# Feed-forward stage: granularity of the running absolute-maximum reduction over gated activations on the vector engine, with its semaphore counts

A Trainium2 kernel in raw Bass, reviewed for correctness before it was run.

## The reference

~~~python
import numpy as np
import jax
import jax.numpy as jnp
def _softmax(x, axis=-1):
    return jax.nn.softmax(x, axis=axis)
def _gelu(x):
    return jax.nn.gelu(x, approximate=True)
def _silu(x):
    return jax.nn.silu(x)
def _sigmoid(x):
    return jax.nn.sigmoid(x)
def _layernorm(x, axis=-1, eps=1e-05):
    m = jnp.mean(x, axis=axis, keepdims=True)
    v = jnp.var(x, axis=axis, keepdims=True)
    return (x - m) / jnp.sqrt(v + eps)
def _scatter_add(tgt, idx, src, axis=0):
    return tgt.at[idx].add(src)
def _segment_sum(src, seg, n):
    return jax.ops.segment_sum(src, seg, n)
kernel_name = 'mk_vit_tower_d1_tok_img1024_r4_6ee2b9'
def setup_inputs(seed: int=0):
    np.random.seed(seed)
    _w = jnp.asarray
    def _rec_inputs():
        import jax
        import jax.numpy as jnp
        _rk = jax.random.key(seed)
        x = -0.00016672 + 0.999947 * jax.random.normal(jax.random.fold_in(_rk, 1), (64, 3, 112, 112), jnp.float32)
        return x
    x = _rec_inputs()
    def _L0_tok_setup():
        import jax, jax.numpy as jnp
        import numpy as np
        P = 16
        Q_EPS = 1e-05
        def _rms_norm(x):
            return x * jax.lax.rsqrt(jnp.mean(x * x, axis=-1, keepdims=True) + 1e-06)
        def _act_quant(x):
            scale = 127.0 / jnp.clip(jnp.max(jnp.abs(x), axis=-1, keepdims=True), Q_EPS, None)
            return jnp.clip(jnp.round(x * scale), -128.0, 127.0) / scale
        def _weight_quant(w):
            scale = 1.0 / jnp.clip(jnp.mean(jnp.abs(w)), Q_EPS, None)
            return jnp.clip(jnp.round(w * scale), -1.0, 1.0) / scale
        key = jax.random.key(seed)
        k1, k2, k3, k4 = jax.random.split(key, 4)
        B, C, H, W = (64, 3, 96, 96)
        D = 256
        Din = P * P * C
        return {'x': jax.random.normal(k1, (B, C, H, W), jnp.float32), 'weight': jax.random.normal(k2, (D, Din), jnp.float32) * 0.02, 'class_token': jax.random.normal(k3, (1, 1, D), jnp.float32), 'pos_embedding': jax.random.normal(k4, (1, 1, D), jnp.float32)}
    _L0_tok_all = _L0_tok_setup()
    _L0_tok_in = {k: v for k, v in _L0_tok_all.items() if k in ('weight', 'class_token', 'pos_embedding')}
    del _L0_tok_all
    def _L0_attn_setup():
        import jax, jax.numpy as jnp
        import numpy as np
        WINDOWS = (128, 256, 512)
        NUM_HEADS = 16
        DIM = 256
        LN_EPS = 1e-05
        def _layer_norm(x, g, b):
            mu = jnp.mean(x, axis=-1, keepdims=True)
            var = jnp.mean(jnp.square(x - mu), axis=-1, keepdims=True)
            return (x - mu) * jax.lax.rsqrt(var + LN_EPS) * g + b
        def _scale_attention(x, L, ws, Wq, bq, Wk, bk, Wv, bv, Wo, bo, g, beta):
            B, _, D = x.shape
            H = NUM_HEADS
            hd = D // H
            pad = -L % ws
            xp = jnp.pad(x, ((0, 0), (0, pad), (0, 0)))
            Lp = L + pad
            def proj(W, b):
                y = xp @ W.T + b
                return y.reshape(B, Lp, H, hd).transpose(0, 2, 1, 3)
            q = proj(Wq, bq)
            k = proj(Wk, bk)
            v = proj(Wv, bv)
            scores = jnp.einsum('bhqd,bhkd->bhqk', q, k) * jnp.sqrt(jnp.float32(hd))
            causal = jnp.triu(jnp.ones((Lp, Lp), dtype=bool), k=1)
            scores = jnp.where(causal, -jnp.inf, scores)
            m = jnp.max(scores, axis=-1, keepdims=True)
            e = jnp.exp(scores - m)
            e = jnp.where(causal, 0.0, e)
            w = e / (jnp.sum(e, axis=-1, keepdims=True) + 1e-06)
            out = jnp.einsum('bhqk,bhkd->bhqd', w, v)
            out = out.transpose(0, 2, 1, 3).reshape(B, Lp, D)
            out = out @ Wo.T + bo
            out = _layer_norm(out, g, beta)
            return out[:, :L]
        key = jax.random.key(seed)
        ks = jax.random.split(key, 8)
        D, S = (DIM, len(WINDOWS))
        w = lambda k, shape: (0.02 * jax.random.normal(k, shape)).astype(jnp.float32)
        return {'x': jax.random.normal(ks[0], (1, 128, D), dtype=jnp.float32), 'Wq': w(ks[1], (S, D, D)), 'bq': jnp.zeros((S, D), jnp.float32), 'Wk': w(ks[2], (S, D, D)), 'bk': jnp.zeros((S, D), jnp.float32), 'Wv': w(ks[3], (S, D, D)), 'bv': jnp.zeros((S, D), jnp.float32), 'Wo': w(ks[4], (S, D, D)), 'bo': jnp.zeros((S, D), jnp.float32), 'ln_g': jnp.ones((S, D), jnp.float32), 'ln_b': jnp.zeros((S, D), jnp.float32), 'Wout': w(ks[5], (D, S * D)), 'bout': jnp.zeros((D,), jnp.float32), 'ln2_g': jnp.ones((D,), jnp.float32), 'ln2_b': jnp.zeros((D,), jnp.float32)}
    _L0_attn_all = _L0_attn_setup()
    _L0_attn_in = {k: v for k, v in _L0_attn_all.items() if k in ('Wq', 'bq', 'Wk', 'bk', 'Wv', 'bv', 'Wo', 'bo', 'ln_g', 'ln_b', 'Wout', 'bout', 'ln2_g', 'ln2_b')}
    del _L0_attn_all
    def _L0_ffn_setup():
        import jax, jax.numpy as jnp
        import numpy as np
        QMAX = 127.0
        def _ste_round(v):
            return v + jax.lax.stop_gradient(jnp.round(v) - v)
        def _act_fake_quant(x, clip_factor):
            scale = jax.nn.sigmoid(clip_factor) * jnp.max(jnp.abs(x)) / QMAX
            return jnp.clip(_ste_round(x / scale), -QMAX - 1.0, QMAX) * scale
        def _weight_fake_quant(w):
            scale = jnp.max(jnp.abs(w), axis=1, keepdims=True) / QMAX
            return jnp.clip(_ste_round(w / scale), -QMAX - 1.0, QMAX) * scale
        key = jax.random.key(seed)
        k1, k2, k3, k4 = jax.random.split(key, 4)
        B, S, H, I = (8, 2048, 256, 704)
        return {'x': jax.random.normal(k1, (B, S, H), dtype=jnp.float32), 'clip_x': jnp.full((1,), 4.0, dtype=jnp.float32), 'clip_down': jnp.full((1,), 4.0, dtype=jnp.float32), 'w_gate': jax.random.normal(k2, (I, H), dtype=jnp.float32) * 0.02, 'w_up': jax.random.normal(k3, (I, H), dtype=jnp.float32) * 0.02, 'w_down': jax.random.normal(k4, (H, I), dtype=jnp.float32) * 0.02}
    _L0_ffn_all = _L0_ffn_setup()
    _L0_ffn_in = {k: v for k, v in _L0_ffn_all.items() if k in ('clip_x', 'clip_down', 'w_gate', 'w_up', 'w_down')}
    del _L0_ffn_all
    return {'x': x, 'L0_tok_weight': _L0_tok_in['weight'], 'L0_tok_class_token': _L0_tok_in['class_token'], 'L0_tok_pos_embedding': _L0_tok_in['pos_embedding'], 'L0_attn_Wq': _L0_attn_in['Wq'], 'L0_attn_bq': _L0_attn_in['bq'], 'L0_attn_Wk': _L0_attn_in['Wk'], 'L0_attn_bk': _L0_attn_in['bk'], 'L0_attn_Wv': _L0_attn_in['Wv'], 'L0_attn_bv': _L0_attn_in['bv'], 'L0_attn_Wo': _L0_attn_in['Wo'], 'L0_attn_bo': _L0_attn_in['bo'], 'L0_attn_ln_g': _L0_attn_in['ln_g'], 'L0_attn_ln_b': _L0_attn_in['ln_b'], 'L0_attn_Wout': _L0_attn_in['Wout'], 'L0_attn_bout': _L0_attn_in['bout'], 'L0_attn_ln2_g': _L0_attn_in['ln2_g'], 'L0_attn_ln2_b': _L0_attn_in['ln2_b'], 'L0_ffn_clip_x': _L0_ffn_in['clip_x'], 'L0_ffn_clip_down': _L0_ffn_in['clip_down'], 'L0_ffn_w_gate': _L0_ffn_in['w_gate'], 'L0_ffn_w_up': _L0_ffn_in['w_up'], 'L0_ffn_w_down': _L0_ffn_in['w_down']}
def reference(x, L0_tok_weight, L0_tok_class_token, L0_tok_pos_embedding, L0_attn_Wq, L0_attn_bq, L0_attn_Wk, L0_attn_bk, L0_attn_Wv, L0_attn_bv, L0_attn_Wo, L0_attn_bo, L0_attn_ln_g, L0_attn_ln_b, L0_attn_Wout, L0_attn_bout, L0_attn_ln2_g, L0_attn_ln2_b, L0_ffn_clip_x, L0_ffn_clip_down, L0_ffn_w_gate, L0_ffn_w_up, L0_ffn_w_down):
    import jax
    import jax.numpy as jnp
    def _L0_tok_ref(x, weight, class_token, pos_embedding):
        import jax, jax.numpy as jnp
        import numpy as np
        P = 16
        Q_EPS = 1e-05
        def _rms_norm(x):
            return x * jax.lax.rsqrt(jnp.mean(x * x, axis=-1, keepdims=True) + 1e-06)
        def _act_quant(x):
            scale = 127.0 / jnp.clip(jnp.max(jnp.abs(x), axis=-1, keepdims=True), Q_EPS, None)
            return jnp.clip(jnp.round(x * scale), -128.0, 127.0) / scale
        def _weight_quant(w):
            scale = 1.0 / jnp.clip(jnp.mean(jnp.abs(w)), Q_EPS, None)
            return jnp.clip(jnp.round(w * scale), -1.0, 1.0) / scale
        B, C, H, W = x.shape
        h, w = (H // P, W // P)
        patches = x.reshape(B, C, h, P, w, P).transpose(0, 2, 4, 3, 5, 1).reshape(B, h * w, P * P * C)
        xn = _rms_norm(patches)
        xq = xn + jax.lax.stop_gradient(_act_quant(xn) - xn)
        wq = weight + jax.lax.stop_gradient(_weight_quant(weight) - weight)
        proj = jnp.einsum('bnd,od->bno', xq, wq)
        cls = jnp.broadcast_to(class_token, (B, 1, proj.shape[-1]))
        out = jnp.concatenate([cls, proj], axis=1) + pos_embedding
        return out
    def _L0_attn_ref(x, Wq, bq, Wk, bk, Wv, bv, Wo, bo, ln_g, ln_b, Wout, bout, ln2_g, ln2_b):
        import jax, jax.numpy as jnp
        import numpy as np
        WINDOWS = (128, 256, 512)
        NUM_HEADS = 16
        DIM = 256
        LN_EPS = 1e-05
        def _layer_norm(x, g, b):
            mu = jnp.mean(x, axis=-1, keepdims=True)
            var = jnp.mean(jnp.square(x - mu), axis=-1, keepdims=True)
            return (x - mu) * jax.lax.rsqrt(var + LN_EPS) * g + b
        def _scale_attention(x, L, ws, Wq, bq, Wk, bk, Wv, bv, Wo, bo, g, beta):
            B, _, D = x.shape
            H = NUM_HEADS
            hd = D // H
            pad = -L % ws
            xp = jnp.pad(x, ((0, 0), (0, pad), (0, 0)))
            Lp = L + pad
            def proj(W, b):
                y = xp @ W.T + b
                return y.reshape(B, Lp, H, hd).transpose(0, 2, 1, 3)
            q = proj(Wq, bq)
            k = proj(Wk, bk)
            v = proj(Wv, bv)
            scores = jnp.einsum('bhqd,bhkd->bhqk', q, k) * jnp.sqrt(jnp.float32(hd))
            causal = jnp.triu(jnp.ones((Lp, Lp), dtype=bool), k=1)
            scores = jnp.where(causal, -jnp.inf, scores)
            m = jnp.max(scores, axis=-1, keepdims=True)
            e = jnp.exp(scores - m)
            e = jnp.where(causal, 0.0, e)
            w = e / (jnp.sum(e, axis=-1, keepdims=True) + 1e-06)
            out = jnp.einsum('bhqk,bhkd->bhqd', w, v)
            out = out.transpose(0, 2, 1, 3).reshape(B, Lp, D)
            out = out @ Wo.T + bo
            out = _layer_norm(out, g, beta)
            return out[:, :L]
        B, L, D = x.shape
        outs = []
        for i, ws in enumerate(WINDOWS):
            outs.append(_scale_attention(x, L, ws, Wq[i], bq[i], Wk[i], bk[i], Wv[i], bv[i], Wo[i], bo[i], ln_g[i], ln_b[i]))
        multi = jnp.concatenate(outs, axis=-1)
        out = multi @ Wout.T + bout
        out = _layer_norm(out, ln2_g, ln2_b)
        return out
    def _L0_ffn_ref(x, clip_x, clip_down, w_gate, w_up, w_down):
        import jax, jax.numpy as jnp
        import numpy as np
        QMAX = 127.0
        def _ste_round(v):
            return v + jax.lax.stop_gradient(jnp.round(v) - v)
        def _act_fake_quant(x, clip_factor):
            scale = jax.nn.sigmoid(clip_factor) * jnp.max(jnp.abs(x)) / QMAX
            return jnp.clip(_ste_round(x / scale), -QMAX - 1.0, QMAX) * scale
        def _weight_fake_quant(w):
            scale = jnp.max(jnp.abs(w), axis=1, keepdims=True) / QMAX
            return jnp.clip(_ste_round(w / scale), -QMAX - 1.0, QMAX) * scale
        xq = _act_fake_quant(x, clip_x[0])
        gate = jnp.einsum('bsh,ih->bsi', xq, _weight_fake_quant(w_gate))
        up = jnp.einsum('bsh,ih->bsi', xq, _weight_fake_quant(w_up))
        h = _act_fake_quant(jax.nn.silu(gate) * up, clip_down[0])
        return jnp.einsum('bsi,hi->bsh', h, _weight_fake_quant(w_down))
    h = _L0_tok_ref(x, L0_tok_weight, L0_tok_class_token, L0_tok_pos_embedding)
    h = h + _L0_attn_ref(_layernorm(h, axis=-1), L0_attn_Wq, L0_attn_bq, L0_attn_Wk, L0_attn_bk, L0_attn_Wv, L0_attn_bv, L0_attn_Wo, L0_attn_bo, L0_attn_ln_g, L0_attn_ln_b, L0_attn_Wout, L0_attn_bout, L0_attn_ln2_g, L0_attn_ln2_b)
    h = h + _L0_ffn_ref(_layernorm(h, axis=-1), L0_ffn_clip_x, L0_ffn_clip_down, L0_ffn_w_gate, L0_ffn_w_up, L0_ffn_w_down)
    return h
_drawn_inputs = setup_inputs
def setup_inputs(seed=0):
    import zlib
    import numpy as np
    out = dict(_drawn_inputs(seed))
    spreads = {'L0_attn_bq': (0.0, 0.657),
     'L0_attn_bk': (0.0, 0.8),
     'L0_attn_bv': (0.0, 0.1),
     'L0_attn_bo': (0.0, 0.1),
     'L0_attn_ln_g': (1.0, 0.2),
     'L0_attn_ln_b': (0.0, 0.1),
     'L0_attn_bout': (0.0, 0.1),
     'L0_attn_ln2_g': (1.0, 0.2),
     'L0_attn_ln2_b': (0.0, 0.1)}
    factors = {'L0_ffn_w_gate': 3.356, 'L0_ffn_w_up': 2.844, 'L0_ffn_w_down': 3.073}
    for name, (base, spread) in spreads.items():
        noise = np.random.default_rng([zlib.crc32(name.encode()), seed]).standard_normal(out[name].shape)
        drawn = base * np.exp(spread * noise) if base else spread * noise
        out[name] = jnp.asarray(drawn.astype(out[name].dtype))
    for name, factor in factors.items():
        out[name] = (out[name] * factor).astype(out[name].dtype)
    return out
~~~

## The kernel before

This version passed the check below.

Parts that the change does not touch are left out, as marked.

~~~python
import math
from contextlib import ExitStack
import numpy as np
import concourse.bass as bass
from concourse import mybir
F32 = mybir.dt.float32
F32R = mybir.dt.float32r
BF16 = mybir.dt.bfloat16
I8 = mybir.dt.int8
ALU = mybir.AluOpType
ACT = mybir.ActivationFunctionType
AX = mybir.AxisListType
RMAX = bass.bass_isa.ReduceOp.max
RADD = bass.bass_isa.ReduceOp.add
B, CH, IMG, PS = 64, 3, 112, 16
NPATCH = (IMG // PS) ** 2
L = NPATCH + 1
DIN = PS * PS * CH
D = 256
H, HD = 16, 16
NS = 3
I = 704
P = 128
ROWB = 64
GB = 8
GROUPS = B // GB
PAIRS = GB // 2
NPAIR = B // 2
GT = GB * L
KC = D // P
PC = DIN // P
FC = (I + P - 1) // P
FR = I - (FC - 1) * P
HC = H // KC
HR = HC // 2
HP = H // 2
U = NS * PAIRS
MAGIC = 1.5 * 2.0 ** 23
QMAX = 127.0
Q_EPS, RMS_EPS, LN_EPS, SM_EPS = 1e-5, 1e-6, 1e-5, 1e-6
MASKED = -1e30
V = NS * PAIRS
QB = 4
QH = 4
S = NS * GB // QB
LQ = L // 2
KBD = 4
NBANK = 4
OB = 2 * NS * P
NBIAS = OB + NS * D + D
ZB = NS * D
YB = ZB + NS * 2 * D
ROUND = 100
AT = {
# ... lines 55 to 80 left out
    "dve": {
# ... lines 82 to 85 left out
        "norm_x": (81, 84, 90, 100,),
        "max": (114, 118, 126, 128, 138, 143, 149, 156, 169, 176, 182, 193,),
        "soft": (116, 119, 127, 130, 140, 147, 154, 161, 171, 177, 183, 202,),
        "sum": (122, 131, 134, 135, 144, 158, 164, 172, 174, 187, 191, 211,),
# ... lines 90 to 108 left out
def engine_order(engine):
    timed = []
    for kind, ticks in AT[engine].items():
        for n, tick in enumerate(ticks):
            args = ARGS[kind](n) if kind in ARGS else (n,)
            timed.append((tick % ROUND, (kind, *args, -(tick // ROUND))))
    return [step for _, step in sorted(timed)]
ARGS = {
    "k": lambda n: (n // KC, n % KC), "q": lambda n: (n // KC, n % KC),
}
USES_BANK = ("turn_q", "embed", "turn_x", "k", "q", "v", "turn_p", "heads", "project")
GU_CHUNKS = 2 * FC // 3
def round_parts(engine):
    body = engine_order(engine)
    def exists(step, i):
        m = i + step[-1]
        if step[0] in ("sums", "shift", "turn_q") and m >= GROUPS:
            return PAIRS * (m - GROUPS) + step[1] < (GU_CHUNKS + KC if step[0] == "sums" else GU_CHUNKS)
        return 0 <= m < GROUPS
    part = lambda i: [s for s in body if exists(s, i)]
    return [(0, part(0), 1), (1, part(1), 1), (2, body, GROUPS - 2)] + [(i, part(i), 1) for i in range(GROUPS, GROUPS + 4)]
def bank_plan():
    def fills(steps):
        return [(s, a) for s in steps if s[0] in USES_BANK for a in range(2 if s[0] == "turn_p" else 1)]
    order = fills(engine_order("pe"))
    place = {(s[:-1], a): (n % NBANK, n // NBANK, s[-1]) for n, (s, a) in enumerate(order)}
    per_round = [sum(b == p[0] for p in place.values()) for b in range(NBANK)]
    plans, counted, last = [], [0] * NBANK, [None] * NBANK
    for i, steps, rounds in round_parts("pe"):
        used = fills(steps)
        ends = [([None] + [(s, a) for s, a in used if place[s[:-1], a][0] == b])[-1] for b in range(NBANK)]
        if rounds > 1:
            assert ends == last and used == order and counted == [i * c for c in per_round], (ends, last, counted)
        plan, had = {}, [(*s, -1) if s else None for s in last]
        for s, a in used:
            b, n, _ = place[s[:-1], a]
# ... lines 145 to 149 left out
        if rounds > 1:
            counted = [(i + rounds) * c for c in per_round]
        last = [e if e else l for e, l in zip(ends, last)]
    return place, per_round, plans
def layer(nc, x, tok_w, cls, pos, wq, wk, wv, wo, bq, bk, brow, ln_g, ln_b, wout, ln2_g, ln2_b,
# ... lines 155 to 160 left out
    def sb(where, name, shape, dt=F32):
        return where.enter_context(nc.sbuf_tensor(name, shape, dt))
    def sem(name):
        return stack.enter_context(nc.semaphore(name))
# ... lines 165 to 197 left out
    ps_s = stack.enter_context(nc.psum_tensor("ps_s", [P, 2, 2, 512], F32))
    ps_w = stack.enter_context(nc.psum_tensor("ps_w", [P, NBANK, 512], F32))
# ... lines 200 to 242 left out
    SMALL = 16 * 12
# ... lines 244 to 250 left out
    with nc.Block() as block:
# ... lines 252 to 305 left out
        def _(dve):
# ... lines 307 to 315 left out
            dve.wait_ge(loads["tok"], 16)
            nc.vector.tensor_reduce(tok_sum[:, 0:KC], tok_st[:], AX.X, ALU.add,
                                    apply_absolute_value=True).then_inc(tok_chain, 1)
            dve.wait_ge(tok_chain, 1)
            nc.vector.tensor_tensor(tok_sum[:, 2:3], tok_sum[:, 0:1], tok_sum[:, 1:2], ALU.add).then_inc(tok_chain, 1)
            dve.wait_ge(tok_mean, 1)
            nc.vector.tensor_scalar(tok_unit[:], turn_bank(NS)[:, 0:1], 1.0 / (D * DIN), Q_EPS,
                                    ALU.mult, ALU.max).then_inc(tok_chain, 1)
            dve.wait_ge(tok_chain, 3)
            nc.vector.reciprocal(tok_sum[:, 0:1], tok_unit[:]).then_inc(tok_chain, 1)
# ... lines 326 to 329 left out
            dve.wait_ge(tok_chain, 6)
            nc.vector.tensor_scalar(tok_q[:], tok_st[:], -1.0, None, ALU.max).then_inc(tok_chain, 1)
            dve.wait_ge(loads["ident"], 16)
            nc.vector.tensor_copy(id16[:], id32[:]).then_inc(tok_chain, 1)
# ... lines 334 to 353 left out
            dve.wait_ge(loads["wo"], 16)
            nc.vector.tensor_reduce(o_mean[:], st_o[:], AX.X, ALU.add)
            dve.drain()
            nc.vector.tensor_scalar(o_mean[:], o_mean[:], 1.0 / D, None, ALU.mult)
# ... lines 358 to 361 left out
            ob = brow_st[:, OB:OB + NS * D].rearrange("p (s n) -> p s n", s=NS)
            nc.vector.tensor_reduce(b_mean[:], ob, AX.X, ALU.add)
            dve.drain()
            nc.vector.tensor_scalar(b_mean[:], b_mean[:], 1.0 / D, None, ALU.mult)
# ... lines 366 to 390 left out
        def _(pe):
            pe.wait_ge(tok_ones, 1)
            pe.wait_ge(tok_chain, 2)
            nc.tensor.matmul(turn_bank(NS)[:, 0:1], ones32[:], tok_sum[:, 2:3], start=True, stop=True).then_inc(tok_mean, 1)
            pe.wait_ge(loads["small"], SMALL)
            pe.wait_ge(loads["wout"], 16)
# ... lines 397 to 424 left out
            for s in range(NS):
                for kk in range(KC):
                    n = s * KC + kk
                    mm = nc.tensor.matmul(turn_bank(NS)[:, n:n + 1], brow_s[:, ZB + 2 * s * D + kk * P:][:, 0:P], one_row[:, 0:1],
                                          start=True, stop=True)
            mm.then_inc(bo_turned, 1)
            pe.wait_ge(y_row, 1)
            nc.tensor.matmul(ps_w[:, 1, 0:D], one_row[:], brow_s[:, YB:], start=True, stop=True).then_inc(y_row, 1)
            pe.wait_ge(bo_copied, 1)
            for s in range(NS):
                dst = ps_w[0:1, 0, s * D:(s + 1) * D] if s < 2 else turn_bank(NS)[0:1, D:]
                for kk in range(KC):
                    n = s * KC + kk
# ... lines 438 to 445 left out
    ln1 = sb(att, "ln1", [P, PAIRS, 12])
    xf = sb(att, "xf", [P, KC, GT])
    xh = sb(att, "xh", [P, KC, GT], F32R)
    xl = sb(att, "xl", [P, KC, GT], F32R)
    qT = sb(att, "qT", [P, 2, KC, GT])
    kT = sb(att, "kT", [P, 2, KC, GT])
    k_bd = sb(att, "k_bd", [P, KBD, KC, HR, 2 * L])
    v_bd = sb(att, "v_bd", [P, 2, QB, HP, 2 * HD])
# ... lines 454 to 514 left out
    AHEAD = 6
# ... lines 516 to 572 left out
    HALVES = ((0, 0), (ROWB, 1))
    WIDTH = (LQ, L)
    def ffn_chunk(m, p):
        if not isinstance(m, int) or m < GROUPS:
            return None
        return PAIRS * (m - GROUPS) + p
    def ffn_parts(c):
        if c < 4:
            e, f = c // 2, 3 * (c % 2)
            w, rows = (w_gate, w_up)[e], P if c % 2 == 0 else FR
            return ((slice(0, P), slice(0, 2 * D), w[f * P:(f + 2) * P].rearrange("(f p) n -> p f n", p=P)),
                    (slice(0, rows), slice(2 * D, 3 * D), w[(f + 2) * P:(f + 2) * P + rows]))
# ... lines 585 to 592 left out
    with nc.Block() as block:
        @block.sync
        def _(sp):
            def do(step, part):
                kind, m = step[0], part.group(step)
                if kind == "sums":
# ... lines 599 to 601 left out
                    if c is not None:
                        for rows, cols, w in ffn_parts(c):
                            dst = x_in[rows, p % 2, cols]
                            if len(w.shape) == 3:
                                dst = dst.rearrange("p (f n) -> p f n", f=2)
# ... lines 607 to 611 left out
            for b in (0, 1):
                sp.wait_ge(x_loaded[b], 64 * GROUPS + 96)
        @block.scalar
        def _(act):
            def do(step, part):
# ... lines 617 to 625 left out
                if kind == "shift" and ffn_chunk(m, step[1]) is not None:
                    p, c = step[1], ffn_chunk(m, step[1])
                    act.wait_ge(w_inv, c + 1)
                    act.wait_ge(xq_ready, PAIRS * m + p)
                    act.wait_ge(xh_ready, PAIRS * GROUPS)
                    for n, cols in ffn_tiles(c):
                        last = nc.scalar.activation(x_t[:, cols], x_in[:, p % 2, cols], ACT.Identity, scale=winv[:, n:n + 1], bias=magic[:])
                    last.then_inc(shifted, 1)
                elif kind == "shift":
# ... lines 635 to 640 left out
                if kind == "turn_q":
# ... lines 642 to 645 left out
                    if c is not None:
                        w_ps = ps_w[:, bank, 0:PC * P // 2].bitcast(BF16)
                        if c < 4:
                            dst = wgT[:, c // 2, 3 * (c % 2):3 * (c % 2) + 3].rearrange("p f k t -> p (f k t)")
                        else:
                            dst, w_ps = wdT[:, :, (c - 4) * P:(c - 3) * P], w_ps.rearrange("p (f t) -> p f t", f=FC)
                        nc.scalar.copy(dst, w_ps).then_inc(xqT_ready, 1)
# ... lines 653 to 668 left out
                if kind == "k":
# ... lines 670 to 672 left out
                    act.wait_ge(kbd_ready, V * m + (0, -PAIRS, PAIRS)[w] + AHEAD)
                    nc.scalar.activation(kT[:, w % 2, c], ps_w[:, bank, 0:GT], ACT.Identity,
                                         bias=kbias[:, w * KC + c:w * KC + c + 1]).then_inc(k_ready, 1)
                if kind == "q":
# ... lines 677 to 679 left out
                    act.wait_ge(scores_ready, U * m + (0, -PAIRS, PAIRS)[w] + AHEAD)
                    nc.scalar.activation(qT[:, w % 2, c], ps_w[:, bank, 0:GT], ACT.Identity, scale=4.0,
                                         bias=qbias[:, w * KC + c:w * KC + c + 1]).then_inc(q_ready, 1)
                if kind == "v":
# ... lines 684 to 723 left out
        def _(pool):
            def do(step, part):
                kind, m = step[0], part.group(step)
                if kind == "mix2":
# ... lines 728 to 731 left out
                    pool.wait_ge(var_epsf, n + 1)
                    nc.gpsimd.tensor_tensor(rstd3[:, bass.ds(n, 1)], ln3[:, p, 14:15], neg_half[:, 0:1], ALU.pow).then_inc(rf_ready, 1)
                if kind == "sums" and ffn_chunk(m, step[1]) is None:
                    p = step[1]
# ... lines 736 to 743 left out
                if kind == "turn_x":
                    p = step[1]
                    pool.wait_ge(xf_ready, PAIRS * m + p + 1)
                    cols = slice(2 * p * L, (2 * p + 2) * L)
                    nc.gpsimd.tensor_tensor(xl[:, :, cols], xf[:, :, cols], xh[:, :, cols].bitcast(F32), ALU.subtract).then_inc(xl_ready, 1)
                    pool.wait_ge(xn_ready, PAIRS * m + p + 1)
                    nc.gpsimd.tensor_tensor(hidden[:, PAIRS * m + p, :], hidden[:, PAIRS * m + p, :], b2[:], ALU.add).then_inc(hb_ready, 1)
# ... lines 751 to 789 left out
        def _(dve):
# ... lines 791 to 796 left out
            def do(step, part):
                kind, m = step[0], part.group(step)
                if kind == "sums" and ffn_chunk(m, step[1]) is not None:
# ... lines 800 to 803 left out
                    nc.vector.tensor_reduce(wunit[:, ns], x_in[:, p % 2, 0:tiles[-1][1].stop].rearrange("p (f n) -> p f n", f=len(tiles)),
                                            AX.X, ALU.max, apply_absolute_value=True).then_inc(w_max, 1)
                    dve.wait_ge(w_max, c + 1)
                    nc.vector.tensor_scalar(wunit[:, ns], wunit[:, ns], 1.0 / QMAX, None, ALU.mult).then_inc(w_unit, 1)
# ... lines 808 to 814 left out
                elif kind == "sums":
                    p = step[1]
                    n = PAIRS * m + p
                    dve.wait_ge(x_loaded[p % 2], 64 * m + 32 * (p // 2) + 32)
                    nc.vector.tensor_reduce(xs[:, 1, p:p + 1], x_in[:, p % 2], AX.X, ALU.max, apply_absolute_value=True).then_inc(amax_ready, 1)
                    dve.wait_ge(sq_ready, n + 1)
                    nc.vector.tensor_scalar(xs[:, 2, p:p + 1], xs[:, 0, p:p + 1], 1.0 / DIN, RMS_EPS, ALU.mult, ALU.add).then_inc(ms_ready, 1)
                if kind == "scale":
# ... lines 823 to 827 left out
                    dve.wait_ge(fac_chain, 4 * n + 1)
                    nc.vector.tensor_scalar(xs[:, 4, p:p + 1], xs[:, 4, p:p + 1], Q_EPS, 1.0 / QMAX, ALU.max, ALU.mult).then_inc(fac_chain, 1)
                    dve.wait_ge(fac_chain, 4 * n + 2)
                    nc.vector.reciprocal(xs[:, 5, p:p + 1], xs[:, 4, p:p + 1]).then_inc(fac_chain, 1)
# ... lines 832 to 852 left out
                if kind == "norm_x":
# ... lines 854 to 860 left out
                    nc.vector.tensor_scalar(x_n[:, p % 3], hidden[:, n, :], ln1[:, p, 6:7], ln1[:, p, 9:10],
                                            ALU.subtract, ALU.mult).then_inc(xn_ready, 1)
                if kind in ("max", "soft"):
                    u = step[1]
                    s, e = u // 2, u % 2
                    s_ps = ps_s[:, e, :, 0:HC * WIDTH[e]].rearrange("p r (h t) -> p r h t", h=HC)
                    top = nmax[:, s % 2, e].rearrange("p (r h) -> p r h", r=2)
                if kind == "max":
                    dve.wait_ge(scores_ready, U * m + u + 1 + AHEAD)
                    nc.vector.tensor_reduce(top, s_ps, AX.X, ALU.max, negate=True).then_inc(max_ready, 1)
                if kind == "soft":
                    dve.wait_ge(max_ready, U * m + u + 1)
# ... lines 873 to 876 left out
                if kind == "sum":
                    u = step[1]
                    s, e = u // 2, u % 2
                    dve.wait_ge(exp_ready, U * m + u + 1)
                    nc.vector.tensor_reduce(rsum[:, s % 2, e, 0], prob[:, s % 2, e, :, 0:WIDTH[e] + 1], AX.X, ALU.add).then_inc(sum_ready, 1)
                if kind == "over":
                    u = step[1]
# ... lines 884 to 893 left out
                if kind == "project":
# ... lines 895 to 901 left out
                    nc.vector.scalar_tensor_tensor(acc[:, p], ps_w[:, bank, D:2 * D], ln2[:, v, 2:3],
                                                   ybias[:] if v < PAIRS else acc[:, p],
                                                   ALU.mult, ALU.add).then_inc(acc_ready, 1)
                if kind == "mix":
# ... lines 906 to 915 left out
                if kind == "mix2":
# ... lines 917 to 928 left out
                    nc.vector.bn_aggr(st[:, 10:12], st[:, 0:6]).then_inc(st3_chain, 1)
                    nc.vector.tensor_reduce(st[:, 12:13], hidden[:, n, :], AX.X, ALU.max).then_inc(st3_chain, 1)
                    nc.vector.tensor_reduce(st[:, 13:14], hidden[:, n, :], AX.X, ALU.min, negate=True).then_inc(st3_chain, 1)
                    dve.wait_ge(st3_chain, 4 * n + 4)
                    nc.vector.tensor_copy(stat3[:, n, :], st[:, 10:14])
            walk(dve, "dve", do)
        @block.tensor
        def _(pe):
            pe.wait_ge(zeroed, 6)
            pe.sem_inc(scores_ready, AHEAD)
            def do(step, part):
                kind, m = step[0], part.group(step)
                if kind in USES_BANK:
                    bank = part.bank(step)[0]
                    G = ps_w[:, bank]
# ... lines 944 to 965 left out
                if kind in ("k", "q"):
# ... lines 967 to 970 left out
                    for k in range(KC):
                        for wt, xt in ((qk_hi, xh), (qk_hi, xl), (qk_lo, xh)):
                            mm = nc.tensor.matmul(G[:, 0:GT], wt[:, w, q, k, c * P:(c + 1) * P], xt[:, k],
                                                  start=(t == 0), stop=(t == 3 * KC - 1))
                            t += 1
                    part.filled_by(mm, step)
                if kind == "v":
# ... lines 978 to 981 left out
                    for b in range(QB):
                        cols = slice(b * P, (b + 1) * P)
                        tokens = slice((QB * q + b) * L, (QB * q + b + 1) * L)
                        for row, e in HALVES:
                            nc.tensor.matmul(G[row:row + L, cols], ones16[:, 0:L], bias3[:, (e * NS + w) * P:][:, 0:P],
                                             start=True, stop=False, skip_group_check=True)
                        for k in range(KC):
                            for row, e in HALVES:
                                mm = nc.tensor.matmul(G[row:row + L, cols], xf[:, k, tokens], wv_sb[:, w, k, e],
                                                      start=False, stop=(k == KC - 1), skip_group_check=True)
                    part.filled_by(mm, step)
                if kind == "scores":
# ... lines 994 to 999 left out
                    for r in (0, 1):
                        rows = slice(r * ROWB, (r + 1) * ROWB)
                        nc.tensor.matmul(ps_s[:, e, r, 0:HC * W], pick[rows, e].rearrange("p b t -> p (b t)"),
                                         mask16[rows, 0:W].unsqueeze(1).broadcast_to([ROWB, HC, W]),
                                         start=True, stop=False, skip_group_check=True)
                    for c in range(KC):
                        for r in (0, 1):
                            rows = slice(r * ROWB, (r + 1) * ROWB)
                            for b in range(QB):
                                first = (QB * q + b) * L + e * LQ
                                v = 2 * s + b // 2
                                mm = nc.tensor.matmul(ps_s[32 * b:32 * b + LQ, e, r, c * HR * W:(c + 1) * HR * W],
                                                      qT[rows, w % 2, c, first:first + LQ],
                                                      k_bd[rows, v % KBD, c, :, (b % 2) * L:(b % 2) * L + W],
                                                      start=False, stop=True, skip_group_check=True)
                    mm.then_inc(scores_ready, 1)
                if kind == "turn_p":
# ... lines 1017 to 1020 left out
                    for a in (0, 1):
                        G = ps_w[:, part.bank(step, a)[0]]
# ... lines 1023 to 1026 left out
                if kind == "heads":
# ... lines 1028 to 1032 left out
                    for b in range(QB):
                        for j in range(HP):
                            row = 32 * (j % 4)
                            mm = nc.tensor.matmul(o_ps(bank)[row:row + 32, j // 4, b], v_bd[:, s % 2, b, j], pT[:, s % 2, head_slot(j), b],
                                                  start=True, stop=True)
                    part.filled_by(mm, step)
                if kind == "project":
# ... lines 1040 to 1042 left out
                    part.wait_released(pe, step)
                    nc.tensor.matmul(G[:], ones16[:], bias3[:, ZB + 2 * w * D:ZB + 2 * (w + 1) * D], start=True, stop=False)
                    t = 0
                    for c in range(KC):
# ... lines 1047 to 1060 left out
    yT = sb(ffn, "yT", [P, 2, KC, GB, L], BF16)
    gate = sb(ffn, "gate", [P, 2, 2, GT])
    acts = sb(ffn, "acts", [P, FC, B * L])
    hmx = sb(ffn, "hmx", [P, GROUPS * FC])
    hcol = sb(ffn, "hcol", [P, 3, FC])
    h_int = sb(ffn, "h_int", [P, 2, FC, GT], I8)
    h_q = sb(ffn, "h_q", [P, 2, FC, GB, ROWB], BF16)
    o_s = sb(ffn, "o_s", [P, 2, PAIRS, D])
# ... lines 1069 to 1074 left out
    dev_chain = sem("dev_chain")
    y_max = sem("y_max")
    all_max = sem("all_max")
    step_chain = sem("step_chain")
# ... lines 1079 to 1086 left out
    silu_ready = sem("silu_ready")
    acts_ready = sem("acts_ready")
    acts_max = sem("acts_max")
    hstep_chain = sem("hstep_chain")
    h_step = sem("h_step")
# ... lines 1092 to 1103 left out
    FP = FC // 2
    T = 2
    def down_ps(r):
        return (ps_s[:].rearrange("p a b n -> p (a b) n"), ps_w[:])[r][:, :, 0:D]
    with nc.Block() as block:
        @block.sync
        def _(sp):
            with sp.Fori(0, GROUPS) as g:
                sp.wait_ge(result_ready, g + 1 + T)
                for row, b in HALVES:
                    sp.dma_start(out[bass.ds(g * GB, GB)].rearrange("(q two) t d -> two t q d", two=2)[b],
                                 hidden[row:row + L, bass.ds(g * PAIRS, PAIRS), :]).then_inc(stored, 16)
            sp.wait_ge(stored, 32 * GROUPS)
        @block.scalar
        def _(act):
            act.sem_inc(silu_ready, 3)
            nc.scalar.activation(sg[:, :, 1], clip_sig[:], ACT.Silu)
            def y_ints(r, g, pairs=PAIRS - 1):
                act.wait_ge(yq_ready, g - 1 + T)
                for p in range(pairs):
                    n = g * PAIRS + p
                    last = nc.scalar.activation(y_int[:, r, p], hidden[:, n, :], ACT.Identity, scale=tok[:, 2, bass.ds(n, 1)],
                                                bias=tok[:, 3, bass.ds(n, 1)])
                last.then_inc(yint_ready, 1)
            def y_out(r, g):
                act.wait_ge(yT_filled, g + 1 + T)
                need(act, up_filled, g * FP)
                nc.scalar.copy(yT[:, r], ps_w[:, 3].bitcast(BF16).rearrange(
                    "p (k n t) -> p k n t", k=KC, n=GB)[:, :, :, 0:L]).then_inc(yT_ready, 1)
            def silu(r, g, f):
                n = g * FC + f
                act.wait_ge(gate_filled, n + 1)
                act.wait_ge(acts_ready, g * FP + f // 2 - 1 + T)
                nc.scalar.activation(gate[:, (FP * r + f // 2) % 2, f % 2], ps_w[:, f % 3, 0:GT], ACT.Silu,
                                     scale=gu_scale[:, f:f + 1]).then_inc(silu_ready, 1)
            for k in range(KC):
# ... lines 1140 to 1146 left out
            act.wait_ge(step_chain, 3)
            with act.Fori(0, GROUPS // 2 - 1) as g2:
                for r in (0, 1):
                    g = g2 * 2 + r
                    for f in range(FC):
# ... lines 1152 to 1154 left out
                        if f == 3:
                            y_out(1 - r, g + 1)
            for g in (GROUPS - 2, GROUPS - 1):
                for f in range(FC):
                    silu(g % 2, g, f)
                    if f == 3 and g < GROUPS - 1:
                        y_out(1, GROUPS - 1)
            act.wait_ge(hstep_chain, 4)
            with act.Fori(0, GROUPS // 2) as g2:
                for r in (0, 1):
                    g = g2 * 2 + r
                    act.wait_ge(hq_ready, 2 * (g - 1) + 2 * T)
                    for f in range(FC):
                        nc.scalar.activation(h_int[:, r, f], acts[:, f, bass.ds(g * GT, GT)], ACT.Identity,
                                             scale=hcol[:, 2, f:f + 1]).then_inc(hint_ready, 1)
        @block.gpsimd
        def _(pool):
# ... lines 1172 to 1175 left out
            nc.gpsimd.tensor_copy(w_q[:, :, 0:I], w_int[:]).then_inc(wq_ready, 1)
            for g in range(GROUPS):
                pool.wait_ge(yint_ready, g + 1)
                pool.wait_ge(yint3_ready, g + 1)
# ... lines 1180 to 1182 left out
            nc.gpsimd.memset(h_q[:, :, :, :, L:], 0.0).then_inc(f_zeroed, 1)
            for g in range(GROUPS):
                r = g % 2
                for a in (0, 1):
                    fs = slice(FP * a, FP * a + FP)
                    pool.wait_ge(hint_ready, g * FC + FP * (a + 1))
                    pool.wait_ge(down_filled, g - 1 + T)
                    nc.gpsimd.tensor_copy(h_q[:, r, fs, :, 0:L], h_int[:, r, fs].rearrange("p f (n t) -> p f n t", n=GB)).then_inc(hq_ready, 1)
        @block.vector
        def _(dve):
            dve.sem_inc(acts_ready, T)
            dve.sem_inc(down_read, T)
            dve.sem_inc(result_ready, T)
            nc.vector.memset(mx[:], 0.0).then_inc(f_zeroed, 1)
            nc.vector.memset(one_f[:], 1.0).then_inc(f_zeroed, 1)
            mean, rstd = stat3[:, :, 0], rstd3[:]
            nc.vector.tensor_tensor(tok[:, 0], stat3[:, :, 2], mean, ALU.subtract)
            nc.vector.tensor_tensor(tok[:, 1], stat3[:, :, 3], mean, ALU.add).then_inc(dev_chain, 1)
            dve.wait_ge(dev_chain, 1)
            nc.vector.tensor_tensor(tok[:, 0], tok[:, 0], tok[:, 1], ALU.max).then_inc(dev_chain, 1)
            dve.wait_ge(dev_chain, 2)
            nc.vector.tensor_tensor(tok[:, 0], tok[:, 0], rstd, ALU.mult).then_inc(dev_chain, 1)
            dve.wait_ge(dev_chain, 3)
            dve.wait_ge(f_zeroed, 3)
            for row, _ in HALVES:
                nc.vector.tensor_reduce(mx[row:row + L, 0:1], tok[row:row + L, 0], AX.X, ALU.max).then_inc(y_max, 1)
            dve.wait_ge(max_turned, 1)
            nc.vector.tensor_reduce(top[:, 0:1], ps_s[0:1, 0, 0, 0:P], AX.X, ALU.max).then_inc(max_found, 1)
            dve.wait_ge(all_max, 1)
            nc.vector.tensor_scalar(sg[:, 0, 0:1], ps_s[:, 0, 1, 0:1], clip_sig[:, 0:1], 1.0 / QMAX, ALU.mult, ALU.mult).then_inc(step_chain, 1)
            dve.wait_ge(step_chain, 1)
            nc.vector.reciprocal(mx[:, 4:5], sg[:, 0, 0:1]).then_inc(step_chain, 1)
            dve.wait_ge(step_chain, 2)
            nc.vector.tensor_scalar(tok[:, 2], rstd, mx[:, 4:5], None, ALU.mult).then_inc(y_ready, 1)
            dve.wait_ge(y_ready, 1)
            nc.vector.scalar_tensor_tensor(tok[:, 3], mean, -1.0, tok[:, 2], ALU.mult, ALU.mult).then_inc(y_ready, 1)
            nc.vector.tensor_scalar(gu_scale[:], wunit[:, 0:2 * FC], sg[:, 0, 0:1], None, ALU.mult).then_inc(step_chain, 1)
            dve.wait_ge(step_chain, 3)
            def y_ints3(r, g, first=PAIRS - 1):
                dve.wait_ge(yq_ready, g - 1 + T)
                for p in range(first, PAIRS):
                    n = g * PAIRS + p
                    last = nc.vector.tensor_scalar(y_int[:, r, p], hidden[:, n, :], tok[:, 2, bass.ds(n, 1)], tok[:, 3, bass.ds(n, 1)],
                                                   ALU.mult, ALU.add)
                last.then_inc(yint3_ready, 1)
            def products(r, g, ahead):
                cols = bass.ds(g * GT, GT)
                for j in range(FP):
                    n = g * FP + j
                    dve.wait_ge(silu_ready, 2 * n + 2 + 3)
                    dve.wait_ge(up_filled, n + 1 + FP)
                    s = (FP * r + j) % 2
                    nc.vector.tensor_tensor(acts[:, 2 * j:2 * j + 2, cols], ps_s[:, s, :, 0:GT], gate[:, s],
                                            ALU.mult).then_inc(acts_ready, 1)
                    if j == 0 and ahead:
                        y_ints3(r, g + 2)
                dve.wait_ge(acts_ready, g * FP + FP + T)
                nc.vector.tensor_reduce(hmx[:, bass.ds(g * FC, FC)], acts[:, :, cols], AX.X, ALU.max,
                                        apply_absolute_value=True).then_inc(acts_max, 1)
            dve.wait_ge(y_ready, 2)
            y_ints3(0, 0, 2)
            y_ints3(1, 1)
            for k in range(KC):
                dve.wait_ge(wd_turned, k + 1)
                nc.vector.tensor_copy(wdT[:, :, k * P:(k + 1) * P],
                                      ps_s[:, 1, k].bitcast(BF16)[:, 0:FC * P].rearrange("p (f t) -> p f t", f=FC)).then_inc(wd_ready, 1)
            with dve.Fori(0, GROUPS // 2 - 1) as g2:
                for r in (0, 1):
                    products(r, g2 * 2 + r, True)
            products(0, GROUPS - 2, False)
            products(1, GROUPS - 1, False)
            dve.wait_ge(acts_max, GROUPS)
            nc.vector.tensor_reduce(hcol[:, 0], hmx[:].rearrange("p (g f) -> p f g", f=FC), AX.X, ALU.max).then_inc(hstep_chain, 1)
            dve.wait_ge(hstep_chain, 1)
            nc.vector.tensor_tensor(hcol[:, 1], hcol[:, 0], gu_scale[:, FC:], ALU.mult).then_inc(hstep_chain, 1)
            dve.wait_ge(hstep_chain, 2)
            nc.vector.tensor_reduce(mx[:, 2:3], hcol[:, 1], AX.X, ALU.max).then_inc(acts_max, 1)
            dve.wait_ge(max_turned, 2)
            nc.vector.tensor_reduce(top[:, 1:2], ps_s[0:1, 0, 0, 0:P], AX.X, ALU.max).then_inc(max_found, 1)
            dve.wait_ge(all_max, 2)
            nc.vector.tensor_scalar(sg[:, 1, 0:1], ps_s[:, 0, 1, 0:1], clip_sig[:, 1:2], 1.0 / QMAX, ALU.mult, ALU.mult).then_inc(hstep_chain, 1)
            dve.wait_ge(hstep_chain, 3)
            nc.vector.reciprocal(mx[:, 5:6], sg[:, 1, 0:1]).then_inc(h_step, 1)
            dve.wait_ge(h_step, 1)
            nc.vector.tensor_scalar(hcol[:, 2], gu_scale[:, FC:], mx[:, 5:6], None, ALU.mult).then_inc(hstep_chain, 1)
            def scaled(g, r):
                dve.wait_ge(down_filled, g + 1 + T)
                nc.vector.scalar_tensor_tensor(o_s[:, r], down_ps(r), sg[:, 1, 0:1], drow[:].unsqueeze(1).broadcast_to([P, PAIRS, D]),
                                               ALU.mult, ALU.mult).then_inc(down_read, 1)
                dve.wait_ge(down_read, g + 1 + T)
                h = hidden[:, bass.ds(g * PAIRS, PAIRS), :]
                nc.vector.tensor_tensor(h, h, o_s[:, r], ALU.add).then_inc(result_ready, 1)
            with dve.Fori(0, GROUPS // 2) as g2:
                for r in (0, 1):
                    scaled(g2 * 2 + r, r)
        @block.tensor
        def _(pe):
            pe.sem_inc(up_filled, FP)
            pe.sem_inc(yT_filled, T)
            pe.sem_inc(down_filled, T)
            for k in range(KC):
                mm = nc.tensor.matmul(ps_s[:, 1, 0, k * P:(k + 1) * P], wunit[:, 2 * FC + k:2 * FC + k + 1].broadcast_to([P, P]), id32[:],
                                      start=True, stop=True)
            mm.then_inc(drow_filled, 1)
            def find_max(n):
                pe.wait_ge(y_max if n == 0 else acts_max, 2 if n == 0 else GROUPS + 1)
                nc.tensor.transpose(ps_s[0:1, 0, 0, 0:P], mx[:, 2 * n:2 * n + 1], id32[:]).then_inc(max_turned, 1)
                pe.wait_ge(max_found, n + 1)
                nc.tensor.matmul(ps_s[:, 0, 1, 0:1], one_f[:], top[:, n:n + 1], start=True, stop=True).then_inc(all_max, 1)
            def turn_y(r, g):
                pe.wait_ge(yq_ready, g + 1 + T)
                need(pe, yT_ready, g)
                for k in range(KC):
                    for p in range(PAIRS):
                        mm = nc.tensor.transpose(ps_w[:, 3].bitcast(BF16)[:, (k * PAIRS + p) * P:(k * PAIRS + p + 1) * P],
                                                 y_q[:, r, k, p], id16[:])
                mm.then_inc(yT_filled, 1)
            def gate_up(r, g, f):
                n = g * FP + f // 2
                if f == 0:
                    pe.wait_ge(yT_ready, g + 1)
                pe.wait_ge(silu_ready, g * FC + f + 1)
                for k in range(KC):
                    mm = nc.tensor.matmul(ps_w[:, f % 3, 0:GT], wgT[:, 0, f, k], yT[:, r, k], start=(k == 0), stop=(k == KC - 1))
                mm.then_inc(gate_filled, 1)
                if f % 2 == 0:
                    pe.wait_ge(acts_ready, n - 1 + T)
                    if isinstance(g, int) or r == 0:
                        pe.wait_ge(wd_ready, KC)
                for k in range(KC):
                    mm = nc.tensor.matmul(ps_s[:, (FP * r + f // 2) % 2, f % 2, 0:GT], wgT[:, 1, f, k], yT[:, r, k],
                                          start=(k == 0), stop=(k == KC - 1))
                if f % 2 == 1:
                    mm.then_inc(up_filled, 1)
            find_max(0)
            pe.wait_ge(drow_filled, 2)
            pe.wait_ge(wq_ready, 1)
            pe.wait_ge(f_zeroed, 3)
            for k in range(KC):
                for f in range(FC):
                    mm = nc.tensor.transpose(ps_s[:, 1, k].bitcast(BF16)[:, f * P:(f + 1) * P], w_q[:, k, f * P:(f + 1) * P], id16[:])
                mm.then_inc(wd_turned, 1)
            turn_y(0, 0)
            with pe.Fori(0, GROUPS // 2 - 1) as g2:
                for r in (0, 1):
                    for f in range(FC):
                        gate_up(r, g2 * 2 + r, f)
                        if f == 2:
                            turn_y(1 - r, g2 * 2 + r + 1)
            for g in (GROUPS - 2, GROUPS - 1):
                for f in range(FC):
                    gate_up(g % 2, g, f)
                    if f == 2 and g < GROUPS - 1:
                        turn_y(1, GROUPS - 1)
            find_max(1)
            with pe.Fori(0, GROUPS // 2) as g2:
                for r in (0, 1):
                    g = g2 * 2 + r
                    pe.wait_ge(down_read, g - 1 + T)
                    for a in (0, 1):
                        pe.wait_ge(hq_ready, 2 * g + a + 1 + 2 * T)
                        for p in range(PAIRS):
                            for f in range(FP * a, FP * a + FP):
                                mm = nc.tensor.matmul(down_ps(r)[:, p], h_q[:, r, f, 2 * p:2 * p + 2].rearrange("p b t -> p (b t)"),
                                                      wdT[:, f], start=(f == 0), stop=(f == FC - 1), skip_group_check=True)
                    mm.then_inc(down_filled, 1)
    ffn.close()
    stack.close()
def kernel(**inputs):
# ... lines 1352 to 1383 left out
    args = [nc.dram_tensor(f"in_{k}", v.shape, mybir.dt.from_np(v.dtype), kind="ExternalInput").ap() for k, v in arrays.items()]
    out = nc.dram_tensor("out", (B, L, D), F32, kind="ExternalOutput").ap()
# ... lines 1386 to 1389 left out
~~~

## The change

The second fake-quantisation needs the largest absolute value of `acts` per feature chunk. Instead of one reduction over all six chunks at the end of each group, the vector engine now reduces two chunks at a time, one product behind the multiply that wrote them. The reductions fill time while the engine would otherwise wait for the next gate and up tiles, and a shorter reduction remains at the end of each group. The `acts_max` thresholds are scaled to three increments per group.

~~~diff
--- before.py
+++ after.py
@@ -1224,8 +1224,12 @@
                     n = g * PAIRS + p
                     last = nc.vector.tensor_scalar(y_int[:, r, p], hidden[:, n, :], tok[:, 2, bass.ds(n, 1)], tok[:, 3, bass.ds(n, 1)],
                                                    ALU.mult, ALU.add)
                 last.then_inc(yint3_ready, 1)
+            def largest(g, j, done):
+                dve.wait_ge(acts_ready, done + T)
+                nc.vector.tensor_reduce(hmx[:, bass.ds(g * FC + 2 * j, 2)], acts[:, 2 * j:2 * j + 2, bass.ds(g * GT, GT)], AX.X, ALU.max,
+                                        apply_absolute_value=True).then_inc(acts_max, 1)
             def products(r, g, ahead):
                 cols = bass.ds(g * GT, GT)
                 for j in range(FP):
                     n = g * FP + j
@@ -1235,11 +1239,11 @@
                     nc.vector.tensor_tensor(acts[:, 2 * j:2 * j + 2, cols], ps_s[:, s, :, 0:GT], gate[:, s],
                                             ALU.mult).then_inc(acts_ready, 1)
                     if j == 0 and ahead:
                         y_ints3(r, g + 2)
-                dve.wait_ge(acts_ready, g * FP + FP + T)
-                nc.vector.tensor_reduce(hmx[:, bass.ds(g * FC, FC)], acts[:, :, cols], AX.X, ALU.max,
-                                        apply_absolute_value=True).then_inc(acts_max, 1)
+                    if j > 0:
+                        largest(g, j - 1, n)
+                largest(g, FP - 1, g * FP + FP)
             dve.wait_ge(y_ready, 2)
             y_ints3(0, 0, 2)
             y_ints3(1, 1)
             for k in range(KC):
@@ -1250,9 +1254,9 @@
                 for r in (0, 1):
                     products(r, g2 * 2 + r, True)
             products(0, GROUPS - 2, False)
             products(1, GROUPS - 1, False)
-            dve.wait_ge(acts_max, GROUPS)
+            dve.wait_ge(acts_max, FP * GROUPS)
             nc.vector.tensor_reduce(hcol[:, 0], hmx[:].rearrange("p (g f) -> p f g", f=FC), AX.X, ALU.max).then_inc(hstep_chain, 1)
             dve.wait_ge(hstep_chain, 1)
             nc.vector.tensor_tensor(hcol[:, 1], hcol[:, 0], gu_scale[:, FC:], ALU.mult).then_inc(hstep_chain, 1)
             dve.wait_ge(hstep_chain, 2)
@@ -1284,9 +1288,9 @@
                 mm = nc.tensor.matmul(ps_s[:, 1, 0, k * P:(k + 1) * P], wunit[:, 2 * FC + k:2 * FC + k + 1].broadcast_to([P, P]), id32[:],
                                       start=True, stop=True)
             mm.then_inc(drow_filled, 1)
             def find_max(n):
-                pe.wait_ge(y_max if n == 0 else acts_max, 2 if n == 0 else GROUPS + 1)
+                pe.wait_ge(y_max if n == 0 else acts_max, 2 if n == 0 else FP * GROUPS + 1)
                 nc.tensor.transpose(ps_s[0:1, 0, 0, 0:P], mx[:, 2 * n:2 * n + 1], id32[:]).then_inc(max_turned, 1)
                 pe.wait_ge(max_found, n + 1)
                 nc.tensor.matmul(ps_s[:, 0, 1, 0:1], one_f[:], top[:, n:n + 1], start=True, stop=True).then_inc(all_max, 1)
             def turn_y(r, g):
~~~

## The check

The check is the build for the chip, then a run in the instruction-level simulator with its race detector on. The run must end, and the outputs must be finite and agree with the reference within bounds. The ways it can end:

A. it passes
B. a data race: two accesses to the same memory (SBUF, PSUM or DRAM) that nothing orders, a PSUM bank conflict among them
C. a semaphore race: a wait that different increments can meet, or an increment or clear that is not ordered with a wait and can change what the wait sees
D. deadlock or hang: instructions wait on each other for ever, whether the build finds the cycle, the simulator stops, or the run times out
E. NaN or inf turns up in an output or on the way
F. wrong values: finite, but they differ from the reference by more than the check allows
G. a read of memory that was never written or still holds another tile's data, or an access out of bounds
H. the build refuses the kernel: no space, an operand or instruction that the hardware rules do not allow, or a check of the builder such as low-precision accumulation
I. the chip stops the program with an error

## The review, before the run

The constants that matter are GROUPS = 8, FC = 6, FP = 3, GT = 400 and T = 2. `hmx` has 48 columns per partition.

**`acts`, write then read on the vector engine.** This is the riskiest place, because same-engine order alone does not make a read after a write safe.
- `acts_ready` starts at T = 2 and each product adds one. Product n = g·FP + j therefore raises it to n + 1 + T.
- `largest(g, j - 1, n)` is issued after product n and reads the chunks of product n − 1. It waits for `done + T` = n + T, which is exactly the completion of product n − 1.
- Example: for g = 2, j = 1, n = 7, the wait is 9. Product 6 raises the count to 6 + 1 + 2 = 9.
- The last call passes `g * FP + FP`. For g = 2 the wait is 11, and product 8 gives 11.
- Product n may still be writing during the delayed reduction, but it writes `2j:2j+2` while the reduction reads `2j-2:2j`. The two ranges are disjoint.
- No column of `acts` is used by two groups, so there is no write-after-read hazard.

**`acts_ready` as a semaphore.** Only the vector engine raises it, in order. A wait one below the issued count can only be satisfied by the intended product or a later one of the same in-order stream. The ScalarE waits (`g * FP + f // 2 - 1 + T`) and TensorE waits (`n - 1 + T`) count products only. The reductions do not add to this semaphore.

**`hmx` layout.** The destination is `g * FC + 2 * j`, width 2, for j = 0, 1, 2. That covers offsets 0..5 of each group once, 48 columns in all. The final read uses `p (g f) -> p f g` with f = FC, so chunk f sits at g·6 + f, matching chunks 2j and 2j + 1. Every column is written, so no unwritten read remains.

**`acts_max` counts.**
- The `Fori` makes 3 trips of two groups, and two unrolled groups follow, so 8 groups × 3 = 24 increments. `dve.wait_ge(acts_max, FP * GROUPS)` waits for 24.
- The reduction into `mx[:, 2:3]` is the 25th increment, and `find_max(1)` waits for `FP * GROUPS + 1` = 25.
- No earlier increment can reach 25, so TensorE cannot transpose `mx` early.
- Both visible waits were rescaled. A reader of `acts_max` in the lines left out would be weakened, but nothing shown suggests one.

**Progress.** The new reductions wait only on products already issued by the same engine, so they add no edge to a cycle. The `silu_ready` and `up_filled` waits keep their values. `y_ints3(r, g + 2)` still follows product 0 of the same group.

**Ordering that other stages rely on.** The wait for all three products at group end survives inside the last `largest` call. ScalarE's later read of `acts`, after `hstep_chain` reaches 4, is therefore still ordered after every product.

**PSUM and `gate` slots.** The slot index `(FP * r + j) % 2` and the waits that protect it are untouched. The new reduction reads and writes SBUF only.

**Operands.** The input is [128, 2, 400] and the reduction over X gives [128, 2], matching the destination. The dynamic slice of `acts` is the same form that the multiply already uses as its destination. Dynamic offsets on `hmx` were used before; a constant is merely added. Both forms work with an integer g in the two unrolled groups.

**Numerics.** The absolute maximum of the same elements goes into the same columns. Splitting a maximum by chunk changes no value. Padding rows of the sixth chunk are included exactly as before.

The place that deserves the least trust is the delayed `done` argument, which works out exactly, followed by a possible unseen use of `acts_max`.

Chances: A 95%, B 1.5%, C 1%, D 0.7%, E 0.2%, F 0.6%, G 0.3%, H 0.6%, I 0.1%.

Forecast: A

## The result

The version passed the check. It also gave the right result on a Trainium2 chip.

## Which parts matter

Each of these was run through the same check:

- the change without its part at lines 1239 to 1241 (from `dve.wait_ge(acts_ready, g * FP + FP + T)`) of the kernel before: deadlocked ("DeadlockException: Deadlock detected! / simulate(): machine quiescent with 18 timeline(s) still parked — deadlock: /   core 0 I-15587: parked on SemWait { wait: SyncWait { sync_type: semaphore, id: 204, ant_name: Some("hstep_chain"), wait_mode: sem_ge_imm, wait_value: Some(4), wait_reg: None }, receive_overhead_ns: 4 }")
- the change without its part at lines 1254 to 1254 (from `dve.wait_ge(acts_max, GROUPS)`) of the kernel before: failed with a data race ("RaceCondition: Single-core race (core 0) / READ(hmx) without proper synchronization with prior op WRITE(hmx) which is DVE instruction #1354, but this READ is only synchronized with DVE instructions through #1353. / Prior Instruction I-16066 : DVE TensorReduce wait:S[acts_ready]>=25 out=[dt.float32@hmx_set+44:[[48, 128], [1, 2]]] in=[dt.float32@acts_set+9200:[[19200, 128], [3200, 2], [1, 400]]] op=AluOpType.max axis=AxisListType.X apply_absolute_value=True  update:S[acts_max]++1")

## Why

**The delayed reduction and `acts`.** The riskiest access is a VectorE reduction that reads what an earlier VectorE instruction wrote. The Trainium skill's page "VectorE: DVE Perf Modes" reports stale data for consecutive pairs of this kind when no semaphore stands between them. Here at least one VectorE instruction stands between each product and its reduction, which removed the fault in that page's measurement.
- `acts_ready` starts at T = 2, so product n raises it to n + 3.
- `largest(g, j - 1, n)` runs `dve.wait_ge(acts_ready, done + T)`, a wait for n + 2. That is the completion of product n − 1, whose two chunks it reads.
- Product n may still be in flight, but it writes the next two chunks, so the two do not overlap.

The race message in the second run below shows these numbers in the built kernel. Its reduction waits for `S[acts_ready]>=25` and writes at `hmx_set+44`. Column 44 is 7·6 + 2, so g = 7 and chunk pair 1, called with n = 23, and 23 + 2 = 25. Its input offset 9200 is 2·3200 + 7·400, the matching chunk pair and group. A `done` one smaller would leave the product being read unconfirmed (not run). One larger would wait longer than needed inside the loop, and in the call at the end of a group it would wait for a product that VectorE has not yet issued and hang (neither run).

**The count of `acts_max`.** Eight groups with three reductions each give 24 increments. `dve.wait_ge(acts_max, FP * GROUPS)` waits for all 24. The two runs with parts left out show that increments and threshold must change together.

- **The old tail kept, threshold 24.** The old single reduction per group supplies 8 increments. In code order, ScalarE reaches `act.wait_ge(hstep_chain, 4)` after its last Silu. The fourth increment of `hstep_chain` is the VectorE write of `hcol[:, 2]`, which comes after the wait for 24. `acts_max` cannot pass 8, so `hstep_chain` is never raised and ScalarE waits for it. The message prints one of 18 parked timelines, with `wait_value: Some(4)` on `hstep_chain`. That VectorE stands at the wait for 24 is counted from the code.
- **Three reductions per group, threshold still GROUPS = 8.** The eighth increment already falls in group 2, so the wait no longer covers the later reductions. The final read of `hmx` then races. The detector orders the read only through "#1353", and the write at column 44 is "#1354". This fits the code: the last `largest` waits for `acts_ready` at 26, which confirms product 23 but not the reduction issued just after it. Reading "#1353" as product 23 is an inference from that order.

**The second consumer of `acts_max`.** The 25th increment is the reduction into `mx[:, 2:3]`, and `find_max(1)` waits for `FP * GROUPS + 1` = 25. This wait also guards a PSUM bank. `find_max` transposes into `ps_s[0:1, 0, 0, 0:P]`, and product 22 reads slot (3 + 1) % 2 = 0 of `ps_s`. TensorE's last earlier `acts_ready` wait is for 23 − 1 + 2 = 24, which confirms the products only up to 21. Had the threshold stayed at 9, TensorE could have read `mx` before its write and overwritten the bank under product 22 (not run).

**`hmx` layout and values.** `g * FC + 2 * j` covers columns 0 to 47 once, in the order the `p (g f) -> p f g` view expects. A maximum split by chunk is the same maximum.

**Not settled.** Nothing shown says whether the change saves time, or what a wrong threshold in `find_max` would have reported.

## On a chip

This version also gave the right result on a Trainium2 chip, so what a simulator pass leaves open here is mainly whether the shorter reductions really hide in VectorE's idle time; no timing is shown. The Trainium skill's page "VectorE: DVE Perf Modes" measured stale same-engine reads on silicon between consecutive operations without a semaphore, and found that one operation between them removed the fault. Each delayed reduction here has at least one operation between it and its product, so that measurement does not show what this kernel would do on a chip without its `acts_ready` wait; the wait is the explicit order between the two.

## The review in hindsight

The forecast of A was right. Two steps decided it: the arithmetic that product n raises `acts_ready` to n + 1 + T while `largest(g, j - 1, n)` waits for n + T, and the count of 24 increments plus one for `acts_max`. Both left-out runs agree with those counts; one prints the same `acts_ready` wait of 25 for n = 23.

There is one real gap. The review closed PSUM with "the waits that protect it are untouched". That is incomplete. `find_max(1)` writes slot 0 of `ps_s`, which product 22 reads, and TensorE's only wait that orders its transpose after that read is the one on `acts_max`, whose threshold this change rewrote. The review checked that threshold for `mx` alone. The new value of 25 is correct, so the verdict stood, but the bank had not been traced to its real guard.

## What to carry to other kernels

When one completion per iteration becomes several, recount every wait on that semaphore. In the runs here, a threshold too high for its increments deadlocked, and a threshold too low let a read race with a write on the same engine. For an operation delayed by one step, compute the exact value its producer raises and compare it with the wait, because the Trainium skill's page "VectorE: DVE Perf Modes" says that order on one engine alone does not make a read after a write safe.
